# A change to a kernel

A Trainium2 kernel in raw Bass. Each change is traced through the code before it is run; then its result is given, and at the end why.

## The inputs

From the reference program:

~~~python
kernel_name = 'mk_seq_preln_d1_jaxref_r8_4bca52'
_drawn_inputs = setup_inputs
def setup_inputs(seed: int=0):
    np.random.seed(seed)
    _w = jnp.asarray
    def _L0_attn_setup():
        import jax, jax.numpy as jnp
        import numpy as np
        ROPE_BASE = 10000.0
        def _rope_tables(T, head_dim, dtype):
            inv_freq = 1.0 / ROPE_BASE ** (jnp.arange(0, head_dim, 2, dtype=jnp.float32) / head_dim)
            freqs = jnp.arange(T, dtype=jnp.float32)[:, None] * inv_freq[None, :]
            freqs = jnp.repeat(freqs, 2, axis=-1)
            return (jnp.cos(freqs).astype(dtype), jnp.sin(freqs).astype(dtype))
        def _rotate_half(x):
            x = x.reshape(x.shape[:-1] + (-1, 2))
            x1, x2 = (x[..., 0], x[..., 1])
            return jnp.stack((-x2, x1), axis=-1).reshape(x.shape[:-2] + (-1,))
        def _apply_rope(x, cos, sin):
            return x * cos[None, None] + _rotate_half(x) * sin[None, None]
        key = jax.random.key(seed)
        k1, k2, k3 = jax.random.split(key, 3)
        B, T, C = (4, 256, 128)
        x = jax.random.normal(k1, (B, T, C), dtype=jnp.float32)
        W_attn = jax.random.normal(k2, (C, 3 * C), dtype=jnp.float32) * 0.02
        W_proj = jax.random.normal(k3, (C, C), dtype=jnp.float32) * 0.02
        return {'x': x, 'W_attn': W_attn, 'W_proj': W_proj}
    _L0_attn_in = _L0_attn_setup()
    def _L0_ffn_setup():
        import jax, jax.numpy as jnp
        import numpy as np
        from jax.scipy.special import logsumexp
        EPS = 1e-06
        SINKHORN_ITERS = 8
        TEMPERATURE = 1.0
        def sinkhorn(logits):
            t = jnp.log(jnp.clip(logits, EPS)) / TEMPERATURE
            for _ in range(SINKHORN_ITERS):
                t = t - logsumexp(t, axis=-2, keepdims=True)
                t = t - logsumexp(t, axis=-1, keepdims=True)
            return jnp.exp(t)
        key = jax.random.key(seed)
        k1, k2, k3 = jax.random.split(key, 3)
        b, n, d, e, h = (4, 512, 128, 8, 1)
        x = jax.random.normal(k1, (b, n, d), dtype=jnp.float32)
        gate_w = jax.random.normal(k2, (h, d, e), dtype=jnp.float32)
        experts = jax.random.normal(k3, (e, d, d), dtype=jnp.float32) * 0.02
        return {'x': x, 'gate_w': gate_w, 'experts': experts}
    _L0_ffn_in = _L0_ffn_setup()
    _d = {'L0_attn_x': _L0_attn_in['x'], 'L0_attn_W_attn': _L0_attn_in['W_attn'], 'L0_attn_W_proj': _L0_attn_in['W_proj'], 'L0_ffn_gate_w': _L0_ffn_in['gate_w'], 'L0_ffn_experts': _L0_ffn_in['experts']}
    _x0 = _d['L0_attn_x']
    _d['L0_attn_x'] = jax.random.normal(jax.random.fold_in(jax.random.key(seed), 1), (8, 512, 128), dtype=_x0.dtype)
    del _x0
    return _d
def setup_inputs(seed=0):
    import zlib
    import numpy as np
    out = dict(_drawn_inputs(seed))
    spreads = {}
    factors = {'L0_attn_W_attn': 5.65, 'L0_attn_W_proj': 3.685}
    for name, (base, spread) in spreads.items():
        noise = np.random.default_rng([zlib.crc32(name.encode()), seed]).standard_normal(out[name].shape)
        drawn = base * np.exp(spread * noise) if base else spread * noise
        out[name] = jnp.asarray(drawn.astype(out[name].dtype))
    for name, factor in factors.items():
        out[name] = (out[name] * factor).astype(out[name].dtype)
    return out
~~~

## The kernel

This version passes the check below. Parts that the changes do not touch are left out, as marked.

~~~python
import numpy as np
import concourse.bass as bass
from concourse import mybir
from contextlib import ExitStack
F32 = mybir.dt.float32
BF16 = mybir.dt.bfloat16
U32 = mybir.dt.uint32
ACT = mybir.ActivationFunctionType
ALU = mybir.AluOpType
AX = mybir.AxisListType
B, T, C = 8, 512, 128
H, HD = 16, 8
E = 8
P = 128
TB = T // P
PAIRS = H // 2
TOPK = T // E
SINKHORN_ITERS = 8
LN_EPS = 1e-5
CLIP_EPS = 1e-6
Q_PART = [0, 0, 0, 1, 1, 2]
K_PART = [0, 1, 2, 0, 1, 0]
HEAD_ROWS = len(Q_PART) * HD
ROWS_K = 2 * HEAD_ROWS
MAX_ROW = ROWS_K
ALL_K = MAX_ROW + 4
VS = HD + 1
VKB = H * VS + 32
MISC = ["xnT n", "q n", "qs n", "ot3 p", "mx1",
        "k n", "ks n", "yT p", "v n", "ot0", "mx2",
        "proj p", "ot1", "mx3",
        "xn2T p", "logits p", "ot2", "mx0 n"]
MISC_START = ["xnT n", "q n", "qs n", "k n", "ks n", "v n", "mx0 n"]
MISC_END = ["ot3 p", "yT p", "proj p", "xn2T p", "logits p"]
PREV = sum(m.endswith("p") for m in MISC)
NEXT = sum(m.endswith("n") for m in MISC)
class Batch:
    def __init__(self, b, par, prev=True, nxt=True, order=MISC):
        self.b, self.par, self.prev, self.nxt = b, par, prev, nxt
        self.order = [m.split()[0] for m in order
# ... lines 41 to 46 left out
            self.base = len(MISC_START)
        else:
            self.base = b * len(MISC) + (len(MISC_START) - PREV)
    def misc(self, name):
        return self.base + self.order.index(name)
def build(nc, x_in, w_qkv, w_swap, w_proj, gate_w, experts, rope, tri, ident, small, out):
    ctx = ExitStack()
    with ctx:
        def sb(name, shape, dt=F32):
            return ctx.enter_context(nc.sbuf_tensor(name, shape, dt))
        def sem(name):
            return ctx.enter_context(nc.semaphore(name))
        WQKV = sb("WQKV", [P, 3 * C])
        WSWAP = sb("WSWAP", [P, 2 * C])
        WPROJ = sb("WPROJ", [P, C])
        WGATE = sb("WGATE", [P, E])
        WEXP = sb("WEXP", [P, E, C])
        ROPE = sb("ROPE", [P, 4, T])
        TRI = sb("TRI", [P, T])
        IDF = sb("IDF", [P, P])
        IDB = sb("IDB", [P, P], BF16)
        SMALL = sb("SMALL", [P, T + 2 + E])
        RANKC = sb("RANKC", [P, 2], BF16)
        ONES = sb("ONES", [P, P])
        NHALF = sb("NHALF", [P, TB])
        ONER = sb("ONER", [2, PAIRS * T], BF16)
        X = sb("X", [P, B * TB, C])
        LG = sb("LG", [P, B * TB, E])
        QP = [sb(f"QP{i}", [P, PAIRS, T], BF16) for i in range(2)]
        KZ = [[sb(f"KZ{i}{h}", [P, PAIRS, T], BF16) for h in range(2)] for i in range(2)]
        VP = [sb(f"VP{i}", [P, TB * VKB]) for i in range(2)]
        PT = [sb(f"PT{i}", [P, 5, 2 * T]) for i in range(2)]
        XN = sb("XN", [P, TB, C])
        XNT = sb("XNT", [P, T])
        ST = sb("ST", [P, TB, 6])
        MV = sb("MV", [P, TB, 2])
        RSTD = sb("RSTD", [P, TB])
        TC = sb("TC", [P, T])
        TS = sb("TS", [P, T])
        RES = [sb(f"RES{w}", [P, T]) for w in range(2)]
        PARTS = [sb(f"PARTS{w}", [P, 3, T], BF16) for w in range(2)]
        MX = [sb(f"MX{i}", [P, 16]) for i in range(2)]
        NMX = sb("NMX", [P, 8, 2, 2], BF16)
        JUNK = [sb(f"JUNK{i}", [P, T], BF16) for i in range(2)]
        OT = sb("OT", [P, T])
        RSUM = sb("RSUM", [P, TB, 4])
        Y = sb("Y", [P, TB, C])
        YT = sb("YT", [P, T])
        XN2 = sb("XN2", [P, TB, C])
        ST2 = sb("ST2", [P, TB, 6])
        MV2 = sb("MV2", [P, TB, 2])
        RSTD2 = sb("RSTD2", [P, TB])
        XN2S = sb("XN2S", [P, T])
        KT = sb("KT", [P, B, TB, E])
        PROD = sb("PROD", [P, TB, B, E])
        SCALED = sb("SCALED", [P, B, TB, E])
        RINV = sb("RINV", [P, B * TB])
        RSC = sb("RSC", [P, B * TB])
        CSC = sb("CSC", [P, B, E])
        GT = sb("GT", [B * E, T])
        TOPV = sb("TOPV", [B * E, 8])
        TOPI8 = sb("TOPI8", [B * E, 8], U32)
        TOPF = sb("TOPF", [B * E, 2, TOPK])
        IT = sb("IT", [P, B * E // 2])
        OH = [sb(f"OH{i}", [P, T], BF16) for i in range(2)]
        KEY = sb("KEY", [P, B * TB, E])
        KMAX = sb("KMAX", [P, B * TB])
        HARD = sb("HARD", [P, B * TB, E])
        W = sb("W", [P, B * TB * E])
        XS = [sb(f"XS{i}", [P, T]) for i in range(2)]
        PA = [sb(f"PA{i}", [P, 4, C]) for i in range(2)]
        SS = [sb(f"SS{i}", [P, 4, C]) for i in range(2)]
        S2 = [sb(f"S2{i}", [P, 2, C]) for i in range(2)]
        O1 = [sb(f"O1{i}", [P, C]) for i in range(2)]
        OUTB = [sb(f"OUTB{i}", [P, TB, C]) for i in range(2)]
        CH = [ctx.enter_context(nc.psum_tensor(f"CH{i}", [P, 2 * T], F32)) for i in range(2)]
        ROWP = [ctx.enter_context(nc.psum_tensor(f"ROWP{i}", [P, T], F32)) for i in range(2)]
        PVB = ctx.enter_context(nc.psum_tensor("PVB", [P, T], F32))
        MB = ctx.enter_context(nc.psum_tensor("MB", [P, T], F32))
        MBH = MB[:, :].bitcast(BF16)
        MB4 = MB[:, :].rearrange("p (a c) -> p a c", a=TB)
        xn2_dram = nc.dram_tensor("xn2_scratch", [B, P, T], F32, kind="Internal").ap()
        scratch = nc.dram_tensor("parts_scratch", [2, 2, 2, 3, HD, PAIRS, T], BF16, kind="Internal").ap()
        ident_loaded = sem("ident_loaded")
        x_first = sem("x_first_loaded")
        x_rest = sem("x_rest_loaded")
# ... lines 133 to 135 left out
        rows_ready = sem("score_rows_ready")
        row_max = sem("row_max_done")
# ... lines 138 to 145 left out
        ln_stats = sem("ln_stats")
        ln_rstd = sem("ln_rstd")
        xn_ready = sem("xn_ready")
        ln2_stats = sem("ln2_stats")
        ln2_rstd = sem("ln2_rstd")
        xn2_ready = sem("xn2_ready")
# ... lines 152 to 155 left out
        loaded = [sem("q_loaded"), sem("k_loaded")]
# ... lines 157 to 171 left out
        def batches(eng, one):
            one(Batch(0, 0, prev=False))
            with eng.Fori(1, B - 2, 2) as i:
                one(Batch(i, 1))
                one(Batch(i + 1, 0))
            one(Batch(B - 1, 1, nxt=False))
# ... lines 178 to 222 left out
            def one(bt):
                if bt.nxt:
                    trip(bt.b + 1, 1 - bt.par, 0, bt.prev)
                    trip(bt.b + 1, 1 - bt.par, 1, bt.prev)
                if bt.prev:
                    save_xn2(bt)
            def save_xn2(bt):
                sp.wait_ge(misc_free, bt.misc("xn2T") + 1)
                sp.dma_start(xn2_dram[bass.ds(bt.b - 1, 1), :, :].rearrange("a p t -> p (a t)"),
                             XN2S[:, :]).then_inc(xn2_saved, 16)
# ... lines 233 to 235 left out
            def load_xn2(b, par):
                sp.dma_start(XS[par][:, :], xn2_dram[bass.ds(b, 1), :, :].rearrange("a p t -> p (a t)")
                             ).then_inc(xs_ready[par], 16)
            def store(b, par):
                sp.wait_ge(tile_out, 4 * b + 4)
                sp.dma_start(out[bass.ds(b, 1), :, :].rearrange("b (t p) c -> p (b t) c", p=P),
                             OUTB[par][:, :, :]).then_inc(out_saved[par], 16)
# ... lines 243 to 253 left out
        def _(pe):
            def misc(bt, name):
                n = bt.misc(name)
                if not isinstance(n, int) or n > 0:
                    pe.wait_ge(misc_free, n)
            def score_rows(b, par, s, which):
                for r in which:
                    qb, pair, h = r // 4, 2 * s + r % 4 // 2, r % 2
                    if s == 0 and r == 0:
                        pe.wait_ge(loaded[0], 96 * b + 96)
                        pe.wait_ge(loaded[1], 96 * b + 96)
                    if not isinstance(b, int) or 64 * b + 16 * s + r >= 2:
                        pe.wait_ge(row_max, 64 * b + 16 * s + r - 1)
                    n = P * (qb + 1)
                    pe.matmul(ROWP[r % 2][:, 0:n], QP[par][0:ROWS_K, pair, P * qb:n],
                              KZ[par][h][0:ROWS_K, pair, 0:n], start=True, stop=True).then_inc(rows_ready, 1)
            def chunk(bt, s, c):
                b, par = bt.b, bt.par
                if c == 0:
                    pe.wait_ge(misc_free, bt.base if s == 0 else bt.misc(f"mx{s}") + 1)
                if not isinstance(b, int) or 20 * b + 5 * s + c >= 2:
                    pe.wait_ge(exp_done, 20 * b + 5 * s + c - 1)
                bank = CH[(5 * s + c) % 2]
                if c == 2:
                    parts = [(i, 2, 256 * i) for i in range(4)]
                else:
                    i = {0: 0, 1: 1, 3: 2, 4: 3}[c]
                    parts = [(i, 0, 0), (i, 1, T), (i, 3, 2 * T - P)]
                for i, kb, col in parts:
                    pair, n = 2 * s + i // 2, T - P * kb
                    last = pe.matmul(bank[:, col:col + n], KZ[par][i % 2][0:ALL_K, pair, P * kb:P * kb + P],
                                     QP[par][0:ALL_K, pair, P * kb:T], start=True, stop=True)
                last.then_inc(chunk_ready, 1)
            def values(b, par, s, kbs):
                if kbs[0] == 0:
                    pe.wait_ge(causal_done, 20 * b + 5 * s + 5)
                    if not isinstance(b, int) or 4 * b + s > 0:
                        pe.wait_ge(pv_copied, 4 * b + s)
                for kb in kbs:
                    for i in range(4):
                        ch = (0, 1, 3, 4)[i]
                        c, col = {0: (ch, 0), 1: (ch, T), 2: (2, 256 * i), 3: (ch, 2 * T - P)}[kb]
                        v = VKB * kb + VS * (4 * s + i)
                        last = pe.matmul(PVB[32 * i:32 * i + 32, P * kb:T], VP[par][:, v:v + 32],
                                         PT[s % 2][:, c, col:col + T - P * kb],
                                         start=(kb == 0), stop=(kb == 3))
                if kbs[-1] == 3:
                    last.then_inc(pv_done, 1)
            def transposes(src):
                for t in range(TB):
                    last = pe.transpose(MB[:, P * t:P * t + P], src(t), IDF[:, :])
                return last
            def out_transposed(bt, b, s, name):
                misc(bt, name)
                pe.wait_ge(pv_copied, 4 * b + s + 1)
                transposes(lambda t: OT[:, P * t:P * t + P]).then_inc(misc_full, 1)
            def max_rows(bt, b, s):
                misc(bt, f"mx{s}")
                pe.wait_ge(nmax_ready, 4 * b + s + 1)
                for j in range(2):
                    for qb in range(TB):
                        col = T * j + P * qb
                        last = pe.transpose(MBH[MAX_ROW:MAX_ROW + 4, col:col + P],
                                            NMX[:, 2 * qb + j, :, :].rearrange("p h n -> p (h n)"), IDB[:, :])
                last.then_inc(misc_full, 1)
            def xn_transposed(bt):
                misc(bt, "xnT")
                pe.wait_ge(xn_ready, bt.b + 2)
                transposes(lambda t: XN[:, t, :]).then_inc(misc_full, 1)
            def project(bt, name, weight):
                misc(bt, name)
                pe.matmul(MB[:, :], weight, XNT[:, :], start=True, stop=True).then_inc(misc_full, 1)
            def q(bt): project(bt, "q", WQKV[:, 0:C])
            def qs(bt): project(bt, "qs", WSWAP[:, 0:C])
            def k(bt): project(bt, "k", WQKV[:, C:2 * C])
            def ks(bt): project(bt, "ks", WSWAP[:, C:2 * C])
            def by_tiles(bt, name, src, weight, n):
                misc(bt, name)
                for t in range(TB):
                    last = pe.matmul(MB[:, n * t:n * t + n], src[:, P * t:P * t + P], weight,
                                     start=True, stop=True)
                last.then_inc(misc_full, 1)
            def v(bt): by_tiles(bt, "v", XNT, WQKV[:, 2 * C:3 * C], C)
            def y_transposed(bt):
                misc(bt, "yT")
                transposes(lambda t: Y[:, t, :]).then_inc(misc_full, 1)
            def proj(bt): by_tiles(bt, "proj", YT, WPROJ[:, :], C)
            def xn2_transposed(bt):
                misc(bt, "xn2T")
                pe.wait_ge(xn2_ready, bt.b)
                transposes(lambda t: XN2[:, t, :]).then_inc(misc_full, 1)
            def logits(bt): by_tiles(bt, "logits", XN2S, WGATE[:, :], E)
            EXTRA_N = {(0, 1): xn_transposed, (0, 2): q, (0, 3): qs, (1, 0): k, (1, 1): ks, (1, 3): v}
            EXTRA_P = {(1, 2): y_transposed, (2, 0): proj, (3, 0): xn2_transposed, (3, 2): logits}
            pe.wait_ge(ident_loaded, 16)
            pe.wait_ge(built, 8)
            start = Batch(-1, 1, order=MISC_START)
            xn_transposed(start)
            pe.wait_ge(weights, 128)
            for op in (q, qs, k, ks, v):
                op(start)
            score_rows(0, 0, 0, range(16))
            max_rows(start, 0, 0)
            pe.wait_ge(one_rows, 64)
            def one(bt):
                b, par = bt.b, bt.par
                for s in range(4):
                    nb, npar, ns = (b, par, s + 1) if s < 3 else (b + 1, 1 - par, 0)
                    vb, vpar, vs = (b, par, s - 1) if s > 0 else (b - 1, 1 - par, 3)
                    has_next, has_values = s < 3 or bt.nxt, s > 0 or bt.prev
                    for c in range(4):
                        if has_next:
                            score_rows(nb, npar, ns, range(4 * c, 4 * c + 4))
                        chunk(bt, s, c)
                        if has_values and c > 0:
                            values(vb, vpar, vs, ((0,), (1,), (2, 3))[c - 1])
                        if bt.nxt and (s, c) in EXTRA_N:
                            EXTRA_N[s, c](bt)
                        if bt.prev and (s, c) in EXTRA_P:
                            EXTRA_P[s, c](bt)
                    chunk(bt, s, 4)
                    if has_values:
                        out_transposed(bt, vb, vs, f"ot{vs}")
                    if has_next:
                        max_rows(bt, nb, ns)
# ... lines 379 to 424 left out
        def _(act):
            def take(bt, name, dst, src):
                act.wait_ge(misc_full, bt.misc(name) + 1)
                act.activation(dst, src, ACT.Copy).then_inc(misc_free, 1)
            def xn_taken(bt): take(bt, "xnT", XNT[:, :], MB[:, :])
# ... lines 430 to 437 left out
            def y_taken(bt): take(bt, "yT", YT[:, :], MB[:, :])
            def xn2_taken(bt):
                if not isinstance(bt.b, int) or bt.b > 1:
                    act.wait_ge(xn2_saved, 16 * bt.b - 16)
                take(bt, "xn2T", XN2S[:, :], MB[:, :])
            def cut(b, w, i):
                act.wait_ge(resid[w], 3 * b + i + 1)
                if i == 0 and not (isinstance(b, int) and b == 0):
                    act.wait_ge(stored[w], 32 * b)
                act.activation(PARTS[w][:, i, :], RES[w][:, :], ACT.Copy).then_inc(part[w], 1)
            def exps(b, s, c):
                act.wait_ge(chunk_ready, 20 * b + 5 * s + c + 1)
                if c == 0 and not (isinstance(b, int) and 4 * b + s < 2):
                    act.wait_ge(pv_done, 4 * b + s - 1)
                act.activation(PT[s % 2][:, c, :], CH[(5 * s + c) % 2][:, :], ACT.Exp).then_inc(exp_done, 1)
            def values_taken(b, s):
                act.wait_ge(pv_done, 4 * b + s + 1)
                act.activation(OT[:, :], PVB[:, :], ACT.Copy).then_inc(pv_copied, 1)
            CUTS = {(1, 0): [(0, 0)], (1, 2): [(0, 1)], (1, 4): [(0, 2), (1, 0)], (2, 1): [(1, 1)], (2, 3): [(1, 2)]}
            EXTRA_N = {(0, 1): xn_taken, (1, 3): v_taken}
            EXTRA_P = {(1, 2): y_taken, (3, 0): xn2_taken}
            start = Batch(-1, 1, order=MISC_START)
            xn_taken(start)
            for w in range(2):
# ... lines 462 to 465 left out
            def one(bt):
                for s in range(4):
                    vb, vs = (bt.b, s - 1) if s > 0 else (bt.b - 1, 3)
                    for c in range(5):
                        exps(bt.b, s, c)
                        if c == 3 and (s > 0 or bt.prev):
                            values_taken(vb, vs)
                        if bt.nxt and (s, c) in EXTRA_N:
                            EXTRA_N[s, c](bt)
                        if bt.prev and (s, c) in EXTRA_P:
                            EXTRA_P[s, c](bt)
                        if bt.nxt:
                            for w, i in CUTS.get((s, c), ()):
                                cut(bt.b + 1, w, i)
            batches(act, one)
            end = Batch(B, 0, order=MISC_END)
            values_taken(B - 1, 3)
# ... lines 483 to 485 left out
            def weigh(b):
                for t in range(TB):
                    act.wait_ge(y_full, 4 * b + t + 1)
                    if not isinstance(b, int) or b > 0 or t >= 2:
                        act.wait_ge(lower, 4 * b + t - 1)
                    for e in range(4):
                        last = act.activation(PA[t % 2][:, e, :], CH[t % 2][:, T + C * e:T + C * e + C], ACT.Copy,
                                              scale=W[:, bass.ds(32 * b + (8 * t + 4 + e), 1)])
                    last.then_inc(pa_ready, 1)
            weigh(0)
            with act.Fori(1, B) as b:
                weigh(b)
        @block.gpsimd
        def _(pool):
            pool.memset(NHALF[:, :], -0.5)
            pool.memset(ONES[:, :], 1.0).then_inc(built, 1)
            pool.memset(ONER[:, :], 1.0).then_inc(built, 1)
            for i in range(2):
                pool.memset(KZ[i][1][:, :, :].rearrange("p a t -> p (a t)").bitcast(U32), 0).then_inc(built, 1)
            def rstd(b, stats, mv, dst, done):
                pool.wait_ge(stats, b + 1)
                pool.nop(nofuse=True)
                pool.tensor_scalar(dst[:, :], mv[:, :, 1], LN_EPS, None, ALU.add)
                pool.drain()
                pool.tensor_tensor(dst[:, :], dst[:, :], NHALF[:, :], ALU.pow).then_inc(done, 1)
            def rotate(bt, w):
                b = bt.b + 1
                pool.wait_ge(misc_free, bt.misc(("qs", "ks")[w]) + 1)
                if not (isinstance(b, int) and b == 0):
                    pool.wait_ge(part[w], 3 * b)
                pool.tensor_tensor(RES[w][:, :], TC[:, :], TS[:, :], ALU.add).then_inc(resid[w], 1)
            def subtract(b, w, i):
                pool.wait_ge(part[w], 3 * b + i + 1)
                pool.tensor_tensor(RES[w][:, :], RES[w][:, :], PARTS[w][:, i, :], ALU.subtract).then_inc(resid[w], 1)
            def causal(b, s, c):
                pool.wait_ge(exp_done, 20 * b + 5 * s + c + 1)
                pool.nop(nofuse=True)
                p = PT[s % 2][:, c, :]
                if c == 2:
                    views = [(p.rearrange("p (i t) -> p i t", i=4)[:, :, 0:P], 4)]
                else:
                    views = [(p.rearrange("p (i t) -> p i t", i=2)[:, :, 0:P], 2), (p[:, 2 * T - P:2 * T], 1)]
                for v, n in views:
                    pattern = [[0, n], [1, P]] if n > 1 else [[1, P]]
                    last = pool.affine_select(out=v, in_=v, pattern=pattern, compare_op=ALU.is_ge, fill=0.0,
                                              base=0, channel_multiplier=-1)
                last.then_inc(causal_done, 1)
            rstd(0, ln_stats, MV, RSTD, ln_rstd)
            start = Batch(-1, 1, order=MISC_START)
            for w in range(2):
                rotate(start, w)
                subtract(0, w, 0)
                subtract(0, w, 1)
            NEXT_OPS = {(0, 0): [lambda bt: rstd(bt.b + 1, ln_stats, MV, RSTD, ln_rstd)],
                        (0, 4): [lambda bt: rotate(bt, 0)],
                        (1, 1): [lambda bt: subtract(bt.b + 1, 0, 0)],
                        (1, 3): [lambda bt: subtract(bt.b + 1, 0, 1), lambda bt: rotate(bt, 1)],
                        (2, 0): [lambda bt: subtract(bt.b + 1, 1, 0)],
                        (2, 2): [lambda bt: subtract(bt.b + 1, 1, 1)]}
            def one(bt):
                for s in range(4):
                    for c in range(5):
                        causal(bt.b, s, c)
                        if bt.nxt:
                            for op in NEXT_OPS.get((s, c), ()):
                                op(bt)
                        if bt.prev and (s, c) == (2, 2):
                            rstd(bt.b - 1, ln2_stats, MV2, RSTD2, ln2_rstd)
            batches(pool, one)
            rstd(B - 1, ln2_stats, MV2, RSTD2, ln2_rstd)
            def finish(b, par):
                if not isinstance(b, int) or b >= 2:
                    pool.wait_ge(out_saved[par], 8 * (b - par))
                for t in range(TB):
                    pool.wait_ge(lower, 4 * b + t + 1)
                    pool.tensor_tensor(O1[t % 2][:, :], S2[t % 2][:, 0, :], S2[t % 2][:, 1, :], ALU.add)
                    pool.drain()
                    pool.tensor_tensor(OUTB[par][:, t, :], O1[t % 2][:, :],
                                       X[:, bass.ds(4 * b + t, 1), :].rearrange("p a c -> p (a c)"),
                                       ALU.add).then_inc(tile_out, 1)
            finish(0, 0)
            finish(1, 1)
# ... lines 568 to 571 left out
        def _(dve):
            dve.memset(KZ[0][0][:, :, :].rearrange("p a t -> p (a t)").bitcast(U32), 0).then_inc(built, 1)
            dve.memset(KZ[1][0][:, :, :].rearrange("p a t -> p (a t)").bitcast(U32), 0).then_inc(built, 1)
            def tile_of(b, t):
                return X[:, bass.ds(4 * b + t, 1), :].rearrange("p a c -> p (a c)")
            def statistics(b, st, mv, done):
                for t in range(TB):
                    dve.bn_stats(out=st[:, t, :], in_=tile_of(b, t))
                dve.drain()
                for t in range(TB):
                    last = dve.bn_aggr(out=mv[:, t, :], in_=st[:, t, :])
                last.then_inc(done, 1)
            def normalize(b, mv, rs, got, dst, done):
                dve.wait_ge(got, b + 1)
                for t in range(TB):
                    last = dve.tensor_scalar(dst[:, t, :], tile_of(b, t), mv[:, t, 0:1], rs[:, t:t + 1],
                                             ALU.subtract, ALU.mult)
                last.then_inc(done, 1)
            def turn(bt, name, i, w, dst):
                b = bt.b + 1
                if i % 2 == 0:
                    if w == 1:
                        dve.wait_ge(resid[0], 3 * b + 1)
                    elif not (isinstance(b, int) and b == 0):
                        dve.wait_ge(resid[1], 3 * b - 2)
                dve.wait_ge(misc_full, bt.misc(name) + 1)
                dve.tensor_tensor(dst[:, :], MB[:, :], ROPE[:, i, :], ALU.mult).then_inc(misc_free, 1)
            def row_maxima(b, s, which):
                for r in which:
                    n = P * (r // 4 + 1)
                    dve.wait_ge(rows_ready, 64 * b + 16 * s + r + 1)
                    dve.nop(nofuse=True)
                    dve.tensor_tensor_reduce(out=JUNK[r % 2][:, 0:n], in0=ROWP[r % 2][:, 0:n], in1=TRI[:, T - n:T],
                                             scale=1.0, scalar=-3e38, op0=ALU.add, op1=ALU.max,
                                             accum_out=MX[s % 2][:, r:r + 1]).then_inc(row_max, 1)
            def minus_max(s):
                mx = MX[s % 2][:, :].rearrange("p (a h) -> p a h", h=2)
                dve.drain()
                dve.tensor_scalar(NMX[:, :, :, 0], mx, -1.0, None, ALU.mult)
                dve.drain()
                dve.scalar_tensor_tensor(out=NMX[:, :, :, 1], in0=mx, scalar=-1.0, in1=NMX[:, :, :, 0],
                                         op0=ALU.mult, op1=ALU.subtract).then_inc(nmax_ready, 1)
            def max_rows_taken(bt, par, s):
                dve.wait_ge(misc_full, bt.misc(f"mx{s}") + 1)
                dve.tensor_copy(QP[par][MAX_ROW:MAX_ROW + 4, 2 * s:2 * s + 2, :].rearrange("p a t -> p (a t)"),
                                MBH[MAX_ROW:MAX_ROW + 4, :]).then_inc(misc_free, 1)
            def out_taken(bt, s):
                o = MB[:, :].rearrange("p (t i r) -> p t i r", t=TB, i=4)
                y = Y[:, :, 32 * s:32 * s + 32].rearrange("p t (i d) -> p t i d", i=4)
                dve.wait_ge(misc_full, bt.misc(f"ot{s}") + 1)
                dve.reciprocal(RSUM[:, :, :], o[:, :, :, HD])
                dve.drain()
                dve.tensor_tensor(y, o[:, :, :, 0:HD], RSUM[:, :, :].unsqueeze(3).to_broadcast([P, TB, 4, HD]),
                                  ALU.mult).then_inc(misc_free, 1)
            def add_attention(bt):
                dve.wait_ge(misc_full, bt.misc("proj") + 1)
                xt = X[:, bass.ds(4 * (bt.b - 1), TB), :].rearrange("p t c -> p (t c)")
                dve.tensor_tensor(xt, MB[:, :], xt, ALU.add).then_inc(misc_free, 1)
                dve.drain()
                statistics(bt.b - 1, ST2, MV2, ln2_stats)
            def clip_logits(bt):
                dve.wait_ge(misc_full, bt.misc("logits") + 1)
                dve.tensor_scalar(LG[:, bass.ds(4 * (bt.b - 1), TB), :].rearrange("p t e -> p (t e)"),
                                  MB[:, 0:TB * E], CLIP_EPS, None, ALU.max).then_inc(misc_free, 1)
            EXTRA_N = {(0, 0): lambda bt: statistics(bt.b + 1, ST, MV, ln_stats),
                       (0, 2): lambda bt: turn(bt, "q", 0, 0, TC), (0, 3): lambda bt: turn(bt, "qs", 1, 0, TS),
                       (1, 0): lambda bt: turn(bt, "k", 2, 1, TC), (1, 1): lambda bt: turn(bt, "ks", 3, 1, TS)}
            EXTRA_P = {(2, 0): add_attention, (3, 2): clip_logits}
            dve.wait_ge(x_first, 16)
            statistics(0, ST, MV, ln_stats)
            normalize(0, MV, RSTD, ln_rstd, XN, xn_ready)
            for i in range(2):
                dve.memset(VP[i][:, :], 1.0).then_inc(built, 1)
            dve.wait_ge(ident_loaded, 16)
# ... lines 646 to 651 left out
            turn(start, "qs", 1, 0, TS)
            turn(start, "k", 2, 1, TC)
            turn(start, "ks", 3, 1, TS)
            row_maxima(0, 0, range(16))
            minus_max(0)
            max_rows_taken(start, 0, 0)
            dve.wait_ge(x_rest, 16 * (B - 1))
            def one(bt):
                b, par = bt.b, bt.par
                for s in range(4):
                    nb, npar, ns = (b, par, s + 1) if s < 3 else (b + 1, 1 - par, 0)
                    has_next, has_values = s < 3 or bt.nxt, s > 0 or bt.prev
                    for c in range(4):
                        if has_next:
                            row_maxima(nb, ns, range(4 * c, 4 * c + 4))
                        if bt.nxt and (s, c) in EXTRA_N:
                            EXTRA_N[s, c](bt)
                        if bt.prev and (s, c) in EXTRA_P:
                            EXTRA_P[s, c](bt)
                        if c == 0 and s == 0 and bt.nxt:
                            normalize(b + 1, MV, RSTD, ln_rstd, XN, xn_ready)
                        if c == 3 and s == 2 and bt.prev:
                            normalize(b - 1, MV2, RSTD2, ln2_rstd, XN2, xn2_ready)
                    if has_next:
                        minus_max(ns)
                    if has_values:
                        out_taken(bt, (s - 1) % 4)
                    if has_next:
                        max_rows_taken(bt, npar, ns)
            batches(dve, one)
            end = Batch(B, 0, order=MISC_END)
            out_taken(end, 3)
            add_attention(end)
            normalize(B - 1, MV2, RSTD2, ln2_rstd, XN2, xn2_ready)
            clip_logits(end)
            dve.drain()
            def per_token(v):
                return v[:, :].rearrange("p (b t) -> p b t", b=B).unsqueeze(3).to_broadcast([P, B, TB, E])
# ... lines 690 to 696 left out
            dve.drain()
            dve.tensor_tensor(prod4, KT[:, :, :, :], per_token(RSC), ALU.mult).then_inc(sink_prod, 1)
            def rescale(i):
                dve.wait_ge(sink_sum, i + 1)
# ... lines 701 to 775 left out
_OUT = (B, T, C)
def _layout():
    half, d, pair = np.meshgrid(np.arange(2), np.arange(HD), np.arange(PAIRS), indexing="ij")
# ... lines 779 to 786 left out
    scale = np.float32(1.0) / np.sqrt(np.float32(HD))
# ... lines 788 to 798 left out
def kernel(L0_attn_x, L0_attn_W_attn, L0_attn_W_proj, L0_ffn_gate_w, L0_ffn_experts):
# ... lines 800 to 813 left out
    args = [nc.dram_tensor(f"in_{name}", a.shape, mybir.dt.from_np(a.dtype), kind="ExternalInput").ap()
            for name, a in arrays.items()]
    out = nc.dram_tensor("out_0", _OUT, F32, kind="ExternalOutput").ap()
# ... lines 817 to 820 left out
~~~

## The check

Each version is built for the chip and then run in the instruction-level simulator with its race detector on. The run must end, and the outputs must be finite and agree with the reference within bounds. A version can fail by a data race, a semaphore race, a deadlock, NaN or inf, wrong values, a read of memory that it has not written, or a refusal by the build. The simulator fills memory that was never written with NaN and refuses most reads of bytes that still belong to an earlier tile.

## Change 1, to the kernel above

~~~diff
--- before.py
+++ after.py
@@ -26,10 +26,23 @@
 ALL_K = MAX_ROW + 4
 VS = HD + 1
 VKB = H * VS + 32
-MISC = ["xnT n", "q n", "qs n", "ot3 p", "mx1",
-        "k n", "ks n", "yT p", "v n", "ot0", "mx2",
-        "proj p", "ot1", "mx3",
-        "xn2T p", "logits p", "ot2", "mx0 n"]
+STEP = [("u", 0), ("c", 0), ("u", 1), ("v", 0), ("x", 0), ("u", 2), ("c", 1), ("u", 3), ("x", 1),
+        ("u", 4), ("c", 2), ("u", 5), ("v", 1), ("x", 2), ("u", 6), ("c", 3), ("u", 7), ("x", 3),
+        ("u", 8), ("v", 2), ("u", 9), ("c", 4), ("x", 4)]
+EXTRAS = {(0, 1): "xnT n", (0, 2): "q n", (0, 3): "qs n", (0, 4): "k n",
+          (1, 0): "ks n", (1, 2): "v n", (1, 3): "yT p",
+          (2, 1): "proj p", (3, 0): "xn2T p", (3, 2): "logits p"}
+UNITS = [[(3, i, 0)] for i in range(4)] + [[(2, i, 0), (0, i, 3 * P)] for i in range(4)] + \
+        [[(1, 2 * i, 0), (1, 2 * i + 1, 2 * P)] for i in range(2)]
+NU = len(UNITS)
+NC = 5
+def _shared_bank_order():
+    order = []
+    for s in range(4):
+        order += [EXTRAS[s, x] for x in range(5) if (s, x) in EXTRAS]
+        order += [f"ot{s - 1}" if s > 0 else "ot3 p", f"mx{s + 1}" if s < 3 else "mx0 n"]
+    return order
+MISC = _shared_bank_order()
 MISC_START = ["xnT n", "q n", "qs n", "k n", "ks n", "v n", "mx0 n"]
 MISC_END = ["ot3 p", "yT p", "proj p", "xn2T p", "logits p"]
 PREV = sum(m.endswith("p") for m in MISC)
@@ -47,6 +60,9 @@
             self.base = len(MISC_START)
         else:
             self.base = b * len(MISC) + (len(MISC_START) - PREV)
+    def extra(self, s, x):
+        name, _, kind = EXTRAS.get((s, x), "").partition(" ")
+        return name if (kind == "n" and self.nxt) or (kind == "p" and self.prev) else None
     def misc(self, name):
         return self.base + self.order.index(name)
 def build(nc, x_in, w_qkv, w_swap, w_proj, gate_w, experts, rope, tri, ident, small, out):
@@ -68,7 +84,7 @@
         SMALL = sb("SMALL", [P, T + 2 + E])
         RANKC = sb("RANKC", [P, 2], BF16)
         ONES = sb("ONES", [P, P])
-        NHALF = sb("NHALF", [P, TB])
+        NHALF = sb("NHALF", [P, B * TB])
         ONER = sb("ONER", [2, PAIRS * T], BF16)
         X = sb("X", [P, B * TB, C])
         LG = sb("LG", [P, B * TB, E])
@@ -78,9 +94,9 @@
         PT = [sb(f"PT{i}", [P, 5, 2 * T]) for i in range(2)]
         XN = sb("XN", [P, TB, C])
         XNT = sb("XNT", [P, T])
-        ST = sb("ST", [P, TB, 6])
-        MV = sb("MV", [P, TB, 2])
-        RSTD = sb("RSTD", [P, TB])
+        ST = sb("ST", [P, B * TB, 6])
+        MV = sb("MV", [P, B * TB, 2])
+        RSTD = sb("RSTD", [P, B * TB])
         TC = sb("TC", [P, T])
         TS = sb("TS", [P, T])
         RES = [sb(f"RES{w}", [P, T]) for w in range(2)]
@@ -256,17 +272,18 @@
                 n = bt.misc(name)
                 if not isinstance(n, int) or n > 0:
                     pe.wait_ge(misc_free, n)
-            def score_rows(b, par, s, which):
-                for r in which:
-                    qb, pair, h = r // 4, 2 * s + r % 4 // 2, r % 2
-                    if s == 0 and r == 0:
-                        pe.wait_ge(loaded[0], 96 * b + 96)
-                        pe.wait_ge(loaded[1], 96 * b + 96)
-                    if not isinstance(b, int) or 64 * b + 16 * s + r >= 2:
-                        pe.wait_ge(row_max, 64 * b + 16 * s + r - 1)
-                    n = P * (qb + 1)
-                    pe.matmul(ROWP[r % 2][:, 0:n], QP[par][0:ROWS_K, pair, P * qb:n],
-                              KZ[par][h][0:ROWS_K, pair, 0:n], start=True, stop=True).then_inc(rows_ready, 1)
+            def score_rows(b, par, s, u):
+                n = 4 * NU * b + NU * s + u
+                if s == 0 and u == 0:
+                    pe.wait_ge(loaded[0], 96 * b + 96)
+                    pe.wait_ge(loaded[1], 96 * b + 96)
+                if not isinstance(b, int) or n >= 2:
+                    pe.wait_ge(row_max, n - 1)
+                for qb, i, col in UNITS[u]:
+                    pair, keys = 2 * s + i // 2, P * (qb + 1)
+                    last = pe.matmul(ROWP[u % 2][:, col:col + keys], QP[par][0:ROWS_K, pair, P * qb:keys],
+                                     KZ[par][i % 2][0:ROWS_K, pair, 0:keys], start=True, stop=True)
+                last.then_inc(rows_ready, 1)
             def chunk(bt, s, c):
                 b, par = bt.b, bt.par
                 if c == 0:
@@ -343,8 +360,8 @@
                 pe.wait_ge(xn2_ready, bt.b)
                 transposes(lambda t: XN2[:, t, :]).then_inc(misc_full, 1)
             def logits(bt): by_tiles(bt, "logits", XN2S, WGATE[:, :], E)
-            EXTRA_N = {(0, 1): xn_transposed, (0, 2): q, (0, 3): qs, (1, 0): k, (1, 1): ks, (1, 3): v}
-            EXTRA_P = {(1, 2): y_transposed, (2, 0): proj, (3, 0): xn2_transposed, (3, 2): logits}
+            extras = {"xnT": xn_transposed, "q": q, "qs": qs, "k": k, "ks": ks, "v": v,
+                      "yT": y_transposed, "proj": proj, "xn2T": xn2_transposed, "logits": logits}
             pe.wait_ge(ident_loaded, 16)
             pe.wait_ge(built, 8)
             start = Batch(-1, 1, order=MISC_START)
@@ -352,7 +369,8 @@
             pe.wait_ge(weights, 128)
             for op in (q, qs, k, ks, v):
                 op(start)
-            score_rows(0, 0, 0, range(16))
+            for u in range(NU):
+                score_rows(0, 0, 0, u)
             max_rows(start, 0, 0)
             pe.wait_ge(one_rows, 64)
             def one(bt):
@@ -361,17 +379,15 @@
                     nb, npar, ns = (b, par, s + 1) if s < 3 else (b + 1, 1 - par, 0)
                     vb, vpar, vs = (b, par, s - 1) if s > 0 else (b - 1, 1 - par, 3)
                     has_next, has_values = s < 3 or bt.nxt, s > 0 or bt.prev
-                    for c in range(4):
-                        if has_next:
-                            score_rows(nb, npar, ns, range(4 * c, 4 * c + 4))
-                        chunk(bt, s, c)
-                        if has_values and c > 0:
-                            values(vb, vpar, vs, ((0,), (1,), (2, 3))[c - 1])
-                        if bt.nxt and (s, c) in EXTRA_N:
-                            EXTRA_N[s, c](bt)
-                        if bt.prev and (s, c) in EXTRA_P:
-                            EXTRA_P[s, c](bt)
-                    chunk(bt, s, 4)
+                    for kind, i in STEP:
+                        if kind == "u" and has_next:
+                            score_rows(nb, npar, ns, i)
+                        elif kind == "c":
+                            chunk(bt, s, i)
+                        elif kind == "v" and has_values:
+                            values(vb, vpar, vs, ((0,), (1,), (2, 3))[i])
+                        elif kind == "x" and bt.extra(s, i):
+                            extras[bt.extra(s, i)](bt)
                     if has_values:
                         out_transposed(bt, vb, vs, f"ot{vs}")
                     if has_next:
@@ -453,9 +469,8 @@
             def values_taken(b, s):
                 act.wait_ge(pv_done, 4 * b + s + 1)
                 act.activation(OT[:, :], PVB[:, :], ACT.Copy).then_inc(pv_copied, 1)
-            CUTS = {(1, 0): [(0, 0)], (1, 2): [(0, 1)], (1, 4): [(0, 2), (1, 0)], (2, 1): [(1, 1)], (2, 3): [(1, 2)]}
-            EXTRA_N = {(0, 1): xn_taken, (1, 3): v_taken}
-            EXTRA_P = {(1, 2): y_taken, (3, 0): xn2_taken}
+            CUTS = {(0, 4): (0, 0), (1, 0): (0, 1), (1, 1): (0, 2), (1, 2): (1, 0), (1, 3): (1, 1), (1, 4): (1, 2)}
+            extras = {"xnT": xn_taken, "v": v_taken, "yT": y_taken, "xn2T": xn2_taken}
             start = Batch(-1, 1, order=MISC_START)
             xn_taken(start)
             for w in range(2):
@@ -466,17 +481,15 @@
             def one(bt):
                 for s in range(4):
                     vb, vs = (bt.b, s - 1) if s > 0 else (bt.b - 1, 3)
-                    for c in range(5):
-                        exps(bt.b, s, c)
-                        if c == 3 and (s > 0 or bt.prev):
+                    for kind, i in STEP:
+                        if kind == "c":
+                            exps(bt.b, s, i)
+                            if bt.nxt and (s, i) in CUTS:
+                                cut(bt.b + 1, *CUTS[s, i])
+                        elif (kind, i) == ("v", 2) and (s > 0 or bt.prev):
                             values_taken(vb, vs)
-                        if bt.nxt and (s, c) in EXTRA_N:
-                            EXTRA_N[s, c](bt)
-                        if bt.prev and (s, c) in EXTRA_P:
-                            EXTRA_P[s, c](bt)
-                        if bt.nxt:
-                            for w, i in CUTS.get((s, c), ()):
-                                cut(bt.b + 1, w, i)
+                        elif kind == "x" and bt.extra(s, i) in extras:
+                            extras[bt.extra(s, i)](bt)
             batches(act, one)
             end = Batch(B, 0, order=MISC_END)
             values_taken(B - 1, 3)
@@ -502,12 +515,12 @@
             pool.memset(ONER[:, :], 1.0).then_inc(built, 1)
             for i in range(2):
                 pool.memset(KZ[i][1][:, :, :].rearrange("p a t -> p (a t)").bitcast(U32), 0).then_inc(built, 1)
-            def rstd(b, stats, mv, dst, done):
-                pool.wait_ge(stats, b + 1)
+            def rstd(n, stats, mv, dst, done):
+                pool.wait_ge(stats, n)
                 pool.nop(nofuse=True)
-                pool.tensor_scalar(dst[:, :], mv[:, :, 1], LN_EPS, None, ALU.add)
+                pool.tensor_scalar(dst, mv[:, :, 1], LN_EPS, None, ALU.add)
                 pool.drain()
-                pool.tensor_tensor(dst[:, :], dst[:, :], NHALF[:, :], ALU.pow).then_inc(done, 1)
+                pool.tensor_tensor(dst, dst, NHALF[:, 0:dst.shape[1]], ALU.pow).then_inc(done, 1)
             def rotate(bt, w):
                 b = bt.b + 1
                 pool.wait_ge(misc_free, bt.misc(("qs", "ks")[w]) + 1)
@@ -530,29 +543,29 @@
                     last = pool.affine_select(out=v, in_=v, pattern=pattern, compare_op=ALU.is_ge, fill=0.0,
                                               base=0, channel_multiplier=-1)
                 last.then_inc(causal_done, 1)
-            rstd(0, ln_stats, MV, RSTD, ln_rstd)
+            rstd(1, ln_stats, MV[:, 0:TB], RSTD[:, 0:TB], ln_rstd)
             start = Batch(-1, 1, order=MISC_START)
             for w in range(2):
                 rotate(start, w)
                 subtract(0, w, 0)
                 subtract(0, w, 1)
-            NEXT_OPS = {(0, 0): [lambda bt: rstd(bt.b + 1, ln_stats, MV, RSTD, ln_rstd)],
-                        (0, 4): [lambda bt: rotate(bt, 0)],
-                        (1, 1): [lambda bt: subtract(bt.b + 1, 0, 0)],
-                        (1, 3): [lambda bt: subtract(bt.b + 1, 0, 1), lambda bt: rotate(bt, 1)],
-                        (2, 0): [lambda bt: subtract(bt.b + 1, 1, 0)],
-                        (2, 2): [lambda bt: subtract(bt.b + 1, 1, 1)]}
+            rstd(2, ln_stats, MV[:, TB:], RSTD[:, TB:], ln_rstd)
+            NEXT_OPS = {(0, 3): lambda bt: rotate(bt, 0),
+                        (0, 4): lambda bt: subtract(bt.b + 1, 0, 0),
+                        (1, 0): lambda bt: subtract(bt.b + 1, 0, 1),
+                        (1, 1): lambda bt: rotate(bt, 1),
+                        (1, 2): lambda bt: subtract(bt.b + 1, 1, 0),
+                        (1, 3): lambda bt: subtract(bt.b + 1, 1, 1)}
             def one(bt):
                 for s in range(4):
                     for c in range(5):
                         causal(bt.b, s, c)
-                        if bt.nxt:
-                            for op in NEXT_OPS.get((s, c), ()):
-                                op(bt)
-                        if bt.prev and (s, c) == (2, 2):
-                            rstd(bt.b - 1, ln2_stats, MV2, RSTD2, ln2_rstd)
+                        if bt.nxt and (s, c) in NEXT_OPS:
+                            NEXT_OPS[s, c](bt)
+                        if bt.prev and (s, c) == (2, 3):
+                            rstd(bt.b, ln2_stats, MV2, RSTD2[:, :], ln2_rstd)
             batches(pool, one)
-            rstd(B - 1, ln2_stats, MV2, RSTD2, ln2_rstd)
+            rstd(B, ln2_stats, MV2, RSTD2[:, :], ln2_rstd)
             def finish(b, par):
                 if not isinstance(b, int) or b >= 2:
                     pool.wait_ge(out_saved[par], 8 * (b - par))
@@ -574,19 +587,23 @@
             dve.memset(KZ[1][0][:, :, :].rearrange("p a t -> p (a t)").bitcast(U32), 0).then_inc(built, 1)
             def tile_of(b, t):
                 return X[:, bass.ds(4 * b + t, 1), :].rearrange("p a c -> p (a c)")
-            def statistics(b, st, mv, done):
-                for t in range(TB):
-                    dve.bn_stats(out=st[:, t, :], in_=tile_of(b, t))
-                dve.drain()
-                for t in range(TB):
+            def statistics(tiles, st, mv, done):
+                for t, x in enumerate(tiles):
+                    dve.bn_stats(out=st[:, t, :], in_=x)
+                dve.drain()
+                for t in range(len(tiles)):
                     last = dve.bn_aggr(out=mv[:, t, :], in_=st[:, t, :])
                 last.then_inc(done, 1)
-            def normalize(b, mv, rs, got, dst, done):
-                dve.wait_ge(got, b + 1)
+            def normalize(b, mean, rs, dst, done):
                 for t in range(TB):
-                    last = dve.tensor_scalar(dst[:, t, :], tile_of(b, t), mv[:, t, 0:1], rs[:, t:t + 1],
-                                             ALU.subtract, ALU.mult)
+                    last = dve.tensor_scalar(dst[:, t, :], tile_of(b, t), mean(t), rs(t), ALU.subtract, ALU.mult)
                 last.then_inc(done, 1)
+            def normalize_x(b):
+                normalize(b, lambda t: MV[:, bass.ds(TB * b + t, 1), 0],
+                          lambda t: RSTD[:, bass.ds(TB * b + t, 1)], XN, xn_ready)
+            def normalize_x2(b):
+                dve.wait_ge(ln2_rstd, b + 1)
+                normalize(b, lambda t: MV2[:, t, 0:1], lambda t: RSTD2[:, t:t + 1], XN2, xn2_ready)
             def turn(bt, name, i, w, dst):
                 b = bt.b + 1
                 if i % 2 == 0:
@@ -596,14 +613,16 @@
                         dve.wait_ge(resid[1], 3 * b - 2)
                 dve.wait_ge(misc_full, bt.misc(name) + 1)
                 dve.tensor_tensor(dst[:, :], MB[:, :], ROPE[:, i, :], ALU.mult).then_inc(misc_free, 1)
-            def row_maxima(b, s, which):
-                for r in which:
-                    n = P * (r // 4 + 1)
-                    dve.wait_ge(rows_ready, 64 * b + 16 * s + r + 1)
-                    dve.nop(nofuse=True)
-                    dve.tensor_tensor_reduce(out=JUNK[r % 2][:, 0:n], in0=ROWP[r % 2][:, 0:n], in1=TRI[:, T - n:T],
-                                             scale=1.0, scalar=-3e38, op0=ALU.add, op1=ALU.max,
-                                             accum_out=MX[s % 2][:, r:r + 1]).then_inc(row_max, 1)
+            def row_maxima(b, s, u):
+                dve.wait_ge(rows_ready, 4 * NU * b + NU * s + u + 1)
+                dve.nop(nofuse=True)
+                for qb, i, col in UNITS[u]:
+                    n = P * (qb + 1)
+                    last = dve.tensor_tensor_reduce(out=JUNK[u % 2][:, col:col + n], in0=ROWP[u % 2][:, col:col + n],
+                                                    in1=TRI[:, T - n:T], scale=1.0, scalar=-3e38,
+                                                    op0=ALU.add, op1=ALU.max,
+                                                    accum_out=MX[s % 2][:, 4 * qb + i:4 * qb + i + 1])
+                last.then_inc(row_max, 1)
             def minus_max(s):
                 mx = MX[s % 2][:, :].rearrange("p (a h) -> p a h", h=2)
                 dve.drain()
@@ -628,18 +647,18 @@
                 xt = X[:, bass.ds(4 * (bt.b - 1), TB), :].rearrange("p t c -> p (t c)")
                 dve.tensor_tensor(xt, MB[:, :], xt, ALU.add).then_inc(misc_free, 1)
                 dve.drain()
-                statistics(bt.b - 1, ST2, MV2, ln2_stats)
+                statistics([tile_of(bt.b - 1, t) for t in range(TB)], ST2, MV2, ln2_stats)
             def clip_logits(bt):
                 dve.wait_ge(misc_full, bt.misc("logits") + 1)
                 dve.tensor_scalar(LG[:, bass.ds(4 * (bt.b - 1), TB), :].rearrange("p t e -> p (t e)"),
                                   MB[:, 0:TB * E], CLIP_EPS, None, ALU.max).then_inc(misc_free, 1)
-            EXTRA_N = {(0, 0): lambda bt: statistics(bt.b + 1, ST, MV, ln_stats),
-                       (0, 2): lambda bt: turn(bt, "q", 0, 0, TC), (0, 3): lambda bt: turn(bt, "qs", 1, 0, TS),
-                       (1, 0): lambda bt: turn(bt, "k", 2, 1, TC), (1, 1): lambda bt: turn(bt, "ks", 3, 1, TS)}
-            EXTRA_P = {(2, 0): add_attention, (3, 2): clip_logits}
+            extras = {"q": lambda bt: turn(bt, "q", 0, 0, TC), "qs": lambda bt: turn(bt, "qs", 1, 0, TS),
+                      "k": lambda bt: turn(bt, "k", 2, 1, TC), "ks": lambda bt: turn(bt, "ks", 3, 1, TS),
+                      "proj": add_attention, "logits": clip_logits}
             dve.wait_ge(x_first, 16)
-            statistics(0, ST, MV, ln_stats)
-            normalize(0, MV, RSTD, ln_rstd, XN, xn_ready)
+            statistics([X[:, t, :] for t in range(TB)], ST[:, 0:TB], MV[:, 0:TB], ln_stats)
+            dve.wait_ge(ln_rstd, 1)
+            normalize_x(0)
             for i in range(2):
                 dve.memset(VP[i][:, :], 1.0).then_inc(built, 1)
             dve.wait_ge(ident_loaded, 16)
@@ -652,26 +671,27 @@
             turn(start, "qs", 1, 0, TS)
             turn(start, "k", 2, 1, TC)
             turn(start, "ks", 3, 1, TS)
-            row_maxima(0, 0, range(16))
+            dve.wait_ge(x_rest, 16 * (B - 1))
+            statistics([X[:, t, :] for t in range(TB, B * TB)], ST[:, TB:], MV[:, TB:], ln_stats)
+            for u in range(NU):
+                row_maxima(0, 0, u)
             minus_max(0)
             max_rows_taken(start, 0, 0)
-            dve.wait_ge(x_rest, 16 * (B - 1))
+            dve.wait_ge(ln_rstd, 2)
             def one(bt):
                 b, par = bt.b, bt.par
                 for s in range(4):
                     nb, npar, ns = (b, par, s + 1) if s < 3 else (b + 1, 1 - par, 0)
                     has_next, has_values = s < 3 or bt.nxt, s > 0 or bt.prev
-                    for c in range(4):
-                        if has_next:
-                            row_maxima(nb, ns, range(4 * c, 4 * c + 4))
-                        if bt.nxt and (s, c) in EXTRA_N:
-                            EXTRA_N[s, c](bt)
-                        if bt.prev and (s, c) in EXTRA_P:
-                            EXTRA_P[s, c](bt)
-                        if c == 0 and s == 0 and bt.nxt:
-                            normalize(b + 1, MV, RSTD, ln_rstd, XN, xn_ready)
-                        if c == 3 and s == 2 and bt.prev:
-                            normalize(b - 1, MV2, RSTD2, ln2_rstd, XN2, xn2_ready)
+                    for kind, i in STEP:
+                        if kind == "u" and has_next:
+                            row_maxima(nb, ns, i)
+                        elif kind == "x" and bt.extra(s, i) in extras:
+                            extras[bt.extra(s, i)](bt)
+                        if (s, kind, i) == (0, "u", 1) and bt.nxt:
+                            normalize_x(b + 1)
+                        if (s, kind, i) == (2, "u", 9) and bt.prev:
+                            normalize_x2(b - 1)
                     if has_next:
                         minus_max(ns)
                     if has_values:
@@ -682,7 +702,7 @@
             end = Batch(B, 0, order=MISC_END)
             out_taken(end, 3)
             add_attention(end)
-            normalize(B - 1, MV2, RSTD2, ln2_rstd, XN2, xn2_ready)
+            normalize_x2(B - 1)
             clip_logits(end)
             dve.drain()
             def per_token(v):
~~~

### Trace

1. Hunks in order.
- `STEP`, `EXTRAS`, `UNITS`, `NU`, and a generated `MISC` order; method `extra`.
- `NHALF`, `ST`, `MV`, `RSTD` grow from TB to B*TB entries.
- PE `score_rows`: 10 units per step instead of 16 rows; ROWP halves, `rows_ready`, `row_max` counts.
- PE `extras`, start loop, and step loop follow `STEP`.
- ACT: `CUTS` moved earlier; `values_taken` at ("v",2); extras by name.
- Pool: `rstd` takes a count and slices; `NEXT_OPS` moved earlier; one bulk `rstd(2)`.
- DVE: bulk `statistics`, `normalize_x`, `normalize_x2`, unit `row_maxima`, earlier `x_rest` wait, step loop.

2. MISC order. `_shared_bank_order` gives xnT q qs k ot3 mx1 | ks v yT ot0 mx2 | proj ot1 mx3 | xn2T logits ot2 mx0. That is 18 names with 5 "p" and 7 "n", as before. Batch 0 starts at 7 and has 13 names, ending at 20; batch 1 has base 18+7-5=20. PE issues x0 to x4, then ot, then mx, in the same order. DVE's subsequence (q, qs, k, ot3, mx1, ks, ...) and ACT's (xnT, v, yT, xn2T) keep that order. The `__init__` lines are partly left out; the sizes they use are unchanged.

3. Does a unit fit its ROWP bank? Units 0-3 use 512 columns; 4-7 use 0:384 and 384:512; 8-9 use 0:256 and 256:512. Each fills 2 KiB exactly. Two `start=True` matmuls enter one bank: the Trainium skill's PSUM page says that the flag clears written bits and not data, and nothing accumulates in these columns afterwards, so the first product survives.

4. ROWP reuse. Unit n waits `row_max >= n-1`, meaning unit n-2 is reduced. NU=10 is even, so `u % 2` continues alternating over steps. First trip: n=2 waits 1. Middle: b=3, s=2, u=0 gives n=140, waits 139, where unit 138 is bank 0 too. Last: n=319 waits 318. DVE waits n+1 on `rows_ready`, raised by the last matmul of the unit; the TensorE page says MATMULs complete in program order. On DVE only the second reduction increments; ScalarE/VectorE queues are strict FIFO, so both reads precede it.

5. Row maxima addresses: the index `4*qb+i` equals the old r, with pair `2*s+i//2` and half `i%2`. All 16 columns are covered: qb 3 by units 0-3, qb 2 and 0 by 4-7, qb 1 by 8-9. `minus_max` begins with `dve.drain()`, so the later read of MX is covered. JUNK columns are disjoint within a unit.

6. Bulk statistics. `x_rest` is waited for at 16*7 before tiles 4..31 are read. Could that wait close a cycle? DVE has already finished all start turns, so ACT cuts and Pool subtracts of batch 0 can proceed; Pool's `rstd(2, ...)` comes after those subtracts and waits `ln_stats >= 2`, which DVE raises before any wait on `ln_rstd` 2. The issue of those x DMAs is in left-out lines; the printed Pool stream holds none before its loop.

7. Are the statistics of the right X? `add_attention` of trip b changes rows of batch b-1 only. `normalize_x(b+1)` reads unmodified rows, as the bulk statistics did. MV and RSTD entries 4b+t are computed once, and `normalize_x` reads them after `dve.wait_ge(ln_rstd, 1)` for batch 0 and 2 for the rest. Pool's `rstd(2)` has a [P,28] dst and takes `NHALF[:, 0:28]`, written at the top by its memset over 32 columns.

8. Dynamic scalars: `MV[:, bass.ds(TB * b + t, 1), 0]` and the RSTD operand are [P,1] fp32, one dtype, as the VectorE page requires. `weigh` already passes a register-offset [P,1] operand on ACT; `tile_of` does so for DVE tensors. Register use is partly offset by the dropped per-trip statistics. Left as a small build risk.

9. XN reuse. `normalize_x(b+1)` runs after u1 of step 0; the previous XN was read by xnT, and DVE has since waited for the q product, issued later on PE. PE's xnT at x1 waits `xn_ready >= b+2`, produced at DVE u1, which needs only PE u0, u1. It closes.

10. Rotation chain, trip b, next batch n=b+1. DVE qs at x3 of step 0; Pool `rotate` after causal (0,3) waits for it; DVE k at x4 waits `resid[0] >= 3n+1`, produced by that rotate, so TC and TS are free. ACT cut (0,4) needs the same value; Pool subtract at (0,4) needs that cut; cut (1,0) needs resid 3n+2; subtract (1,0) needs part 3n+2; cut (1,1) needs 3n+3. For w=1: ks at x0 of step 1, rotate at Pool (1,1), cuts (1,2),(1,3),(1,4), subtracts (1,2),(1,3). Each need is met by an earlier position of the other engine, or at the same position by an operation that does not need the waiting one. The next q turn waits `resid[1] >= 3n+1` of this batch. No cycle.

11. Is a later chunk held by these? Pool's causal (0,4) follows rotate, and PE v0 of step 1 needs it; rotate needs only DVE qs, already past. ACT stalled in a cut is released by Pool without a newer exp. It closes.

12. Second LN: proj at (2,1), DVE raises `ln2_stats`; Pool after causal (2,3) waits `bt.b`, the same number as the old b-1+1. DVE stops after u9 for `ln2_rstd`; chunk 3 precedes u7 on PE and ACT's exp 3 precedes v2, so Pool gets there. xn2T at (3,0) comes later. MV2 and RSTD2 are rewritten only after that wait.

13. Values: v0 to v2 keep the `causal_done` and `pv_copied` waits. ACT's `values_taken` before exp 4 waits for `pv_done`, which PE raises before chunk 4. PT reuse keeps `pv_done >= 4b+s-1`.

14. YT, VP, loads. yT at (1,3) precedes ot0, so Y is intact. v at (1,2) follows values of batch b-1 step 3 in PE order. Earlier cuts let loads start earlier, yet after the first of ACT's batch-b exps, hence after batch b-1's chunks. `trip` and `v_taken` are left out; whether either counts `row_max` cannot be seen.

15. Space: the printed buffers total about 204,476 bytes per partition, plus 1,120 gives 205,596 against about 212,992, leaving over 7 KB.

16. Weighing: no fault is found. The riskiest access is the bulk `MV`/`RSTD` read at a register offset, closed by `dve.wait_ge(ln_rstd, 2)`; next is ROWP packing, closed by `pe.wait_ge(row_max, n - 1)`. What remains is unseen counts and build limits. The forecast is a pass.

Verdict before the run: it passes the check (chance of passing: 83 in 100).

### Result

The version passed the check.

## Why change 1 passed

A near version deadlocked:

~~~text
DeadlockException: Deadlock detected!
simulate(): machine quiescent with 31 timeline(s) still parked — deadlock:
  core 0 I-2381: parked on SemWait { wait: SyncWait { sync_type: semaphore, id: 122, ant_name: Some("q_residual"), wait_mode: sem_ge_imm, wait_value: Some(1), wait_reg: None }, receive_overhead_ns: 8 }
  core 0 I-288: parked on SemWait { wait: SyncWait { sync_type: semaphore, id: 115, ant_name: Some("misc_free"), wait_mode: sem_ge_imm, wait_value: Some(4), wait_reg: None }, receive_overhead_ns: 29 }
[cut]
~~~

From that version to this one:

~~~diff
--- before.py
+++ after.py
@@ -545,5 +545,4 @@
                 last.then_inc(causal_done, 1)
             rstd(1, ln_stats, MV[:, 0:TB], RSTD[:, 0:TB], ln_rstd)
-            rstd(2, ln_stats, MV[:, TB:], RSTD[:, TB:], ln_rstd)
             start = Batch(-1, 1, order=MISC_START)
             for w in range(2):
@@ -551,4 +550,5 @@
                 subtract(0, w, 0)
                 subtract(0, w, 1)
+            rstd(2, ln_stats, MV[:, TB:], RSTD[:, TB:], ln_rstd)
             NEXT_OPS = {(0, 3): lambda bt: rotate(bt, 0),
                         (0, 4): lambda bt: subtract(bt.b + 1, 0, 0),
~~~

The easiest place to break is Pool's start-up order, where this change adds a second `rstd`. That call begins with `pool.wait_ge(stats, n)`, here `ln_stats >= 2`. DVE raises the second count only in the bulk `statistics`, after `turn(start, "k", 2, 1, TC)`. That turn first runs `dve.wait_ge(resid[0], 3 * b + 1)`, a wait for 1, and Pool's `rotate(start, 0)` supplies that 1.

In the near version `rstd(2, ...)` stands before the rotates. Pool waits for DVE's statistics, DVE waits for Pool's rotate, and neither moves. The message fits. `q_residual >= 1` is likely `resid[0]`, parked in DVE's k turn or in ACT's first cut; the message names no engine and the semaphore's definition is left out. `misc_free >= 4` is likely PE's `ks`, index 4 in `MISC_START`: xnT, q and qs give 3, and the missing k turn would give the fourth.

Here `rstd(2, ...)` follows the start rotates and subtracts, so `resid[0]` reaches 1 first. The later wait `dve.wait_ge(ln_rstd, 2)` comes after DVE has raised `ln_stats` to 2. The rule comes from the code: each engine runs its own stream in order, and a wait must not precede that stream's own increment on which the awaited event depends.

On a chip. No chip run of this version is shown, and a pass in the simulator leaves that open.

The trace in hindsight. Step 6 decided it: it asked whether the bulk statistics could close a cycle and closed it with "Pool's `rstd(2, ...)` comes after those subtracts". It did not name `resid[0]`, the link that makes this placement necessary; step 10 has that wait for later batches.

Step 11 is false in "rotate needs only DVE qs": in every loop trip the next batch is at least 1, so `rotate` also runs `pool.wait_ge(part[w], 3 * b)`, met by the preceding batch's cuts. Its conclusion stands.

Step 6 leans on start cuts in left-out lines, and step 14 on `trip` and `v_taken`. The pass settles, for the simulator, the build doubt of step 8 and the `row_max` doubt of step 14. The sums of step 15 recount correctly.

To carry over. When per-trip work is gathered into one start-up call, follow the awaited increment back through the producer's earlier waits, and check that none needs something the waiting engine issues only after that call.
